# A change to a kernel

A Trainium2 kernel in raw Bass. Each change is traced through the code before it is run; then its result is given, and at the end why.

## The inputs

From the reference program:

~~~python
kernel_name = 'mk_vit_tower_cls_d4_tok_img768_r4_af86bf'
~~~

The reference program's inputs, by name, type and shape:

~~~text
x: float32 [64, 64, 64, 3]
cls_tok: float32 [1, 1, 192]
L0_tok_W: float32 [768, 192]
L0_tok_b: float32 [192]
L0_tok_pos_emb: float32 [16, 192]
L0_attn_qkv_w: float32 [576, 192]
L0_attn_qkv_b: float32 [576]
L0_attn_proj_w: float32 [192, 192]
L0_attn_proj_b: float32 [192]
L0_attn_q_norm_w: float32 [16]
L0_attn_k_norm_w: float32 [16]
L0_ffn_norm1_w: float32 [192]
L0_ffn_w_qkv: float32 [192, 1152]
L0_ffn_w_out: float32 [768, 192]
L0_ffn_norm2_w: float32 [192]
L0_ffn_w_router: float32 [192, 16]
L0_ffn_w_gate_up: float32 [16, 192, 768]
L0_ffn_w_down: float32 [16, 384, 192]
L1_attn_A_real: float32 [192, 64]
L1_attn_A_imag: float32 [192, 64]
L1_attn_B_mat: float32 [192, 64]
L1_attn_C_mat: float32 [192, 64]
L1_attn_log_delta: float32 [192]
L1_ffn_w1: float32 [768, 192]
L1_ffn_b1: float32 [768]
L1_ffn_alpha_w1: float32 [768]
L1_ffn_alpha_a1: float32 [192]
L1_ffn_w2: float32 [192, 768]
L1_ffn_b2: float32 [192]
L1_ffn_alpha_w2: float32 [192]
L1_ffn_alpha_a2: float32 [768]
L2_attn_qkv_w: float32 [576, 192]
L2_attn_qkv_b: float32 [576]
L2_attn_qkv_B: float32 [576, 192]
L2_attn_proj_w: float32 [192, 192]
L2_attn_proj_b: float32 [192]
L2_attn_proj_B: float32 [192, 192]
L2_ffn_moe0_W1: float32 [192, 768]
L2_ffn_moe0_b1: float32 [768]
L2_ffn_moe0_W2: float32 [768, 192]
L2_ffn_moe0_b2: float32 [192]
L2_ffn_A1_W: float32 [5, 192, 768]
L2_ffn_A1_b: float32 [5, 768]
L2_ffn_A2_W: float32 [5, 768, 192]
L2_ffn_A2_b: float32 [5, 192]
L2_ffn_G_W: float32 [6, 192, 2]
L2_ffn_mids: int32 [64]
L3_attn_sp_w: float32 [16, 192]
L3_attn_sp_b: float32 [16]
L3_attn_in_w: float32 [576, 192]
L3_attn_in_b: float32 [576]
L3_attn_out_w: float32 [192, 192]
L3_attn_out_b: float32 [192]
L3_attn_qw: float32 []
L3_ffn_Wg: float32 [192, 4]
L3_ffn_bg: float32 [4]
L3_ffn_W1: float32 [4, 192, 768]
L3_ffn_b1: float32 [4, 768]
L3_ffn_W2: float32 [4, 768, 192]
L3_ffn_b2: float32 [4, 192]
~~~

## The kernel

This version passes the check below. Parts that the changes do not touch are left out, as marked.

~~~python
from contextlib import ExitStack
import numpy as np
import concourse.bass as bass
from concourse import mybir
from concourse.alu_op_type import AluOpType as ALU
F32 = mybir.dt.float32
BF16 = mybir.dt.bfloat16
I32 = mybir.dt.int32
U32 = mybir.dt.uint32
ACT = mybir.ActivationFunctionType
AX_X = mybir.AxisListType.X
B = 64
# ... lines 13 to 16 left out
HD = 96
# ... lines 18 to 20 left out
NC = 4
IC = B // NC
CW = IC * N
# ... lines 24 to 32 left out
FF = 768
# ... lines 34 to 45 left out
class Env:
    def __init__(self, nc, ctx):
        self.nc, self.ctx, self.of_stage = nc, ctx, []
    def sb(self, name, shape, dt=F32):
        return self.ctx.enter_context(self.nc.sbuf_tensor(name, shape, dt))
    def keep_sem(self, name):
        return self.ctx.enter_context(self.nc.semaphore(name))
    def sem(self, name):
        self.of_stage.append(self.nc.alloc_semaphore(name))
        return self.of_stage[-1]
    def idle_products(self, n, bank):
        for _ in range(n):
            self.nc.tensor.matmul(self.ps[bank], self.ident, self.con[:, 0:512], start=True, stop=True)
# ... lines 59 to 62 left out
def cols(env, name):
    a, n = COLS[name]
    return env.vec[:, a:a + n]
def chunk(ap3, c):
    return ap3[:, :, c * CW:(c + 1) * CW]
class Norm:
    def __init__(self, env, name, x, done, counts, var_banks=(1,) * NC):
        self.env, self.x, self.done, self.counts, self.var_banks = env, x, done, counts, var_banks
# ... lines 71 to 77 left out
    def mean(self, pe, c):
        if c > 0:
            pe.wait_ge(self.centred, c)
        for v in range(c - 1, -1, -1):
            if self.var_banks[v] == 0:
                pe.wait_ge(self.log_var, v + 1)
                break
        pe.wait_ge(self.done, self.counts[c])
        nc, env = self.env.nc, self.env
        for a in range(2):
            last = nc.tensor.matmul(env.ps[0][0:HD, 0:CW], env.mean_w, chunk(env.h, c)[:, a], start=a == 0, stop=a == 1)
        last.then_inc(self.mean_ready, 1)
    def centre(self, dve, c):
        nc, env = self.env.nc, self.env
        dve.wait_ge(self.mean_ready, c + 1)
        nc.vector.tensor_tensor(chunk(self.x, c), chunk(env.h, c), env.ps[0][0:HD, None, 0:CW].broadcast_to([HD, 2, CW]),
                                ALU.subtract).then_inc(self.centred, 1)
    def square(self, act, c):
        nc, env = self.env.nc, self.env
        act.wait_ge(self.centred, c + 1)
        if c >= 2:
            act.wait_ge(self.var_ready, c - 1)
        nc.scalar.activation(env.sq[:, c % 2], chunk(self.x, c), ACT.Square).then_inc(self.squared, 1)
    def var(self, pe, c):
        nc, env = self.env.nc, self.env
        pe.wait_ge(self.squared, c + 1)
        if c > 0:
            pe.wait_ge(self.log_var, c)
        for a in range(2):
            last = nc.tensor.matmul(env.ps[self.var_banks[c]][0:HD, 0:CW], env.mean_w, env.sq[:, c % 2, a], start=a == 0, stop=a == 1)
        last.then_inc(self.var_ready, 1)
    def rstd(self, act, c):
        nc, env = self.env.nc, self.env
        act.wait_ge(self.var_ready, c + 1)
        if c >= 2:
            act.wait_ge(self.ready, c - 1)
        nc.scalar.activation(env.rs[:, c % 2], env.ps[self.var_banks[c]][0:HD, 0:CW], ACT.Ln, bias=env.ln_eps[0:HD, :]).then_inc(self.log_var, 1)
        act.wait_ge(self.log_var, c + 1)
        nc.scalar.activation(env.rs[:, c % 2], env.rs[:, c % 2], ACT.Exp, scale=-0.5).then_inc(self.rstd_ready, 1)
    def scale(self, dve, c):
        nc, env = self.env.nc, self.env
        dve.wait_ge(self.rstd_ready, c + 1)
        nc.vector.tensor_tensor(chunk(self.x, c), chunk(self.x, c), env.rs[:, c % 2, None, :].broadcast_to([HD, 2, CW]),
                                ALU.mult).then_inc(self.ready, 1)
    def overlapped(self, first, second, engine, start, stop=NC, begun=False):
        for c in range(start, stop):
            if c > start or not begun:
                first(engine, c)
            if c > start:
                second(engine, c - 1)
        second(engine, stop - 1)
class Weights:
    def __init__(self, env, region, name, dram):
        self.env, self.region, self.name, self.dram = env, region, name, dram
        self.allocate()
    def sb(self, n, shape, dt=F32):
        return self.region.enter_context(self.env.nc.sbuf_tensor(f"{self.name}_{n}", shape, dt))
    def sem(self, n):
        return self.env.keep_sem(f"{self.name}_{n}")
# ... lines 137 to 153 left out
        self.wv, self.wo = self.sb("wv", [HD, 2, KVH * WD]), self.sb("wo", [128, QH // 2, D])
        self.w_in = self.sem("w_in")
    def load(self, sp):
        for n, w in (("wq", self.wq), ("wk", self.wk), ("wv", self.wv), ("wo", self.wo)):
            sp.dma_start(w[:], self.dram[n]).then_inc(self.w_in, 16)
class QuantisedWeights(Weights):
    def allocate(self):
        NF = FF // 128
        self.w1, self.w2 = self.sb("w1", [HD, 2, FF]), self.sb("w2", [128, NF, D])
        self.rows = self.sb("rows", [(FF + D) // HD, HD])
        self.a1r, self.a2r = self.sb("a1r", [HD, FF]), self.sb("a2r", [128, D])
        self.m1r, self.m2r = self.sb("m1r", [128, D]), self.sb("m2r", [128, FF])
# ... lines 166 to 171 stand in the diff
        d = self.dram
        sp.dma_start(self.rows[0:FF // HD], d["aw1"].rearrange("o (p f) -> (o p) f", f=HD)).then_inc(self.rows_in, 16)
        sp.dma_start(self.rows[FF // HD:], d["aw2"].rearrange("o (p f) -> (o p) f", f=HD)).then_inc(self.rows_in, 16)
        sp.dma_start(self.w1[:], d["w1"]).then_inc(self.w_in, 16)
        sp.dma_start(self.w2[:], d["w2"]).then_inc(self.w_in, 16)
        sp.dma_start(self.m1r[:], d["aa1"].broadcast_to([128, D])).then_inc(self.m_in, 16)
        sp.dma_start(self.m2r[:], d["aa2"].broadcast_to([128, FF])).then_inc(self.m_in, 16)
class ClassWeights(Weights):
    def allocate(self):
        self.w1, self.w2 = self.sb("w1", [HD, 6, 2, FF]), self.sb("w2", [128, 6, FF // 128, D])
        self.gw = self.sb("gw", [HD, 2, NCLS, 2])
        self.gw_in, self.w_in = self.sem("gw_in"), [self.sem(f"w{i}_in") for i in range(6)]
# ... lines 184 to 201 left out
class ExpertWeights(Weights):
    def allocate(self):
        up, down = self.dram["up"], self.dram["down"]
        self.E, rows = up.shape[0], up.shape[1]
        self.wu = self.sb("wu", [rows, self.E, 2, up.shape[3]])
        self.wd = self.sb("wd", [128, self.E, down.shape[1] // 128, D])
        self.w_in = [self.sem(f"w{e}_in") for e in range(self.E)]
    def load(self, sp):
        for e in range(self.E):
            sp.dma_start(self.wu[:, e], self.dram["up"][e]).then_inc(self.w_in[e], 16)
            sp.dma_start(self.wd[:, e], self.dram["down"][e].rearrange("(j p) f -> p j f", p=128)).then_inc(self.w_in[e], 16)
def complex_product(link, V, out_re, out_im, a_re, a_im, b_re, b_im, tmp):
    link(V.tensor_tensor(out_re, a_re, b_re, ALU.mult))
    link(V.tensor_tensor(tmp, a_im, b_im, ALU.mult))
    link(V.tensor_tensor(out_re, out_re, tmp, ALU.subtract))
# ... lines 217 to 219 left out
class Response:
    def __init__(self, env, region, dram):
        nc = env.nc
        def sb(n, shape):
            return region.enter_context(nc.sbuf_tensor("response_" + n, shape, F32))
        self.env, self.prm_dram = env, dram["prm"]
# ... lines 226 to 232 left out
    def on_scalar(self, act):
        nc, d, t = self.env.nc, self.d, self.t
        act.wait_ge(self.dve_step, 2)
        nc.scalar.activation(d[:, :, 1], d[:, :, 0], ACT.Exp, scale=-1.0).then_inc(self.act_step, 1)
# ... lines 237 to 243 left out
    def on_vector(self, dve):
        nc, d, t, prm = self.env.nc, self.d, self.t, self.prm
        V = nc.vector
        ld = cols(self.env, "s1_ld")[0:HD, :]
        C1, C2 = 6.28125, 0.0019353071795864769
        steps = [0]
        def link(ins):
            steps[0] += 1
            ins.then_inc(self.dve_step, 1)
            dve.wait_ge(self.dve_step, steps[0])
# ... lines 254 to 284 left out
        V, t, y, z, tw, sq, prm = self.env.nc.gpsimd, self.t, self.y, self.z, self.tw, self.sq, self.prm
        def link(ins):
            self.steps += 1
            ins.then_inc(self.pool_step, 1)
            pool.wait_ge(self.pool_step, self.steps)
# ... lines 290 to 327 left out
def stage_tokens(env, patches, w, pos, response, ahead=()):
    nc = env.nc
    with ExitStack() as ctx:
# ... lines 331 to 338 left out
        ln = Norm(env, "tok_ln", env.x, placed, [2 * (c + 1) for c in range(NC)])
        block = ctx.enter_context(nc.Block())
        @block.sync
        def _(sp):
            sp.dma_start(ws[:], w).then_inc(w_in, 16)
            for c in range(NC):
                sp.dma_start(px[:, c], patches[c]).then_inc(px_in[c], 16)
            sp.wait_ge(zero_ready, 1)
            sp.dma_start(env.x_slots.rearrange("(t p) f -> p t f", p=128), zero[:, None, :].broadcast_to([128, MOE_TILES, D]))\
                .then_inc(env.slots_zero, 16)
            for weights in ahead:
                weights.load(sp)
            sp.wait_ge(env.slots_zero, 16)
        @block.scalar
        def _(act):
            act.preload_act_table_set("natural_log_exp_and_others")
            act.dma_start(env.vec[:], env.vec_dram).then_inc(env.vec_in, 16)
            act.dma_start(posb[:], pos).then_inc(pos_in, 16)
            act.dma_start(response.prm[:], response.prm_dram).then_inc(response.prm_in, 16)
            act.dma_start(env.con[:], env.con_dram).then_inc(env.con_in, 16)
            act.wait_ge(env.vec_in, 16)
            c3 = cols(env, "cls")[0:HD, :]
            nc.scalar.activation(env.h4[:, :, :, 0], c3[:, :, None].broadcast_to([HD, 2, B]), ACT.Copy).then_inc(cls_in, 1)
            response.on_scalar(act)
            act.preload_act_table_set("natural_log_exp_and_others")
            act.wait_ge(eps_ready, 1)
            ln.overlapped(ln.square, ln.rstd, act, 0)
        @block.gpsimd
        def _(pool):
            pool.memset(zero[:], 0.0).then_inc(zero_ready, 1)
            pool.memset(env.ln_eps[:], LN_EPS)
            pool.memset(env.rms_eps[:], RMS_EPS).then_inc(eps_ready, 1)
            response.on_pool(pool, 0)
# ... lines 372 to 414 left out
def stage_narrow_attention(env, name, weights, rms=False, quantum=False, response=None, ahead=()):
    nc = env.nc
    x, ps = env.x, env.ps
    HP = HN + 1 if quantum else HN
    with ExitStack() as ctx:
        def sb(n, shape, dt=F32):
            return ctx.enter_context(nc.sbuf_tensor(name + "_" + n, shape, dt))
        def sem(n):
            return env.sem(name + "_" + n)
# ... lines 424 to 445 left out
        if quantum:
# ... lines 447 to 451 left out
            xt = sb("xt", [4 * N, 2, 2, 2, HD])
# ... lines 453 to 463 left out
        pt_ready, pt_evicted, ctx_ready, ct_scaled, ct_turned, ctx_evicted, added = (
            sem(n) for n in ("pt_ready", "pt_evicted", "ctx_ready", "ct_scaled", "ct_turned", "ctx_evicted", "added"))
        ln = Norm(env, name + "_ln", x, added, [2 * (c + 1) for c in range(NC)], var_banks=(0,) * NC)
        block = ctx.enter_context(nc.Block())
        NT = 4
        @block.sync
        def _(sp):
            for w in ahead:
                w.load(sp)
        @block.tensor
        def _(pe):
# ... lines 475 to 569 left out
            def weigh(g):
# ... lines 571 to 574 left out
                if g >= 1 and g % GPC == 0:
                    pe.wait_ge(added, 2 * (g // GPC - 1) + 1)
# ... lines 577 to 692 left out
        def _(act):
            pre = name
            def take(c, t):
# ... lines 696 to 704 left out
                bias = cols(env, pre + ("_kb" if is_k else "_qb"))[0:HD, m:m + 1]
                nc.scalar.activation(dst, ps[2 + m][0:HD, 0:CW], ACT.Identity, bias=bias).then_inc(qk_evicted, 1)
# ... lines 707 to 711 left out
            def take_states():
                for m in range(2):
                    act.wait_ge(s_proj, m + 1)
                    nc.scalar.activation(st[:, m, 0:CW], ps[6 + m][:, 0:CW], ACT.Identity,
                                         bias=cols(env, name + ("_spb", "_spbx")[m])).then_inc(s_taken, 1)
# ... lines 717 to 726 left out
            def square_overlaps(g):
# ... lines 728 to 730 left out
                nc.scalar.activation(osq[:, g % 2].rearrange("p f e k -> p (f e k)"), ps[4][:, 2 * HN * N:2 * HN * N + 4 * N],
                                     ACT.Square, scale=HW ** 0.25).then_inc(ov_squared, 1)
            def head_rms(t):
# ... lines 734 to 736 left out
                nc.scalar.activation(rrs[:, t % 2], ps[0][0:HD, 0:CW], ACT.Ln, bias=env.rms_eps[0:HD, :]).then_inc(head_log, 1)
                act.wait_ge(head_log, t + 1)
                nc.scalar.activation(rrs[:, t % 2], rrs[:, t % 2], ACT.Exp, scale=-0.5).then_inc(head_rstd, 1)
            def take_values(g):
                for f in range(GI // 2):
# ... lines 742 to 745 left out
                    nc.scalar.activation(vt[:, g % 2, 2 * f:2 * f + 2].rearrange("p i a f -> p (i a f)"),
                                         ps[5 + n % 2][0:HH * N, 0:4 * HD], ACT.Copy).then_inc(vt_evicted, 1)
                if quantum:
# ... lines 749 to 752 left out
                    nc.scalar.activation(xt[:, g % 2].rearrange("p f a d -> p (f a d)"), ps[5 + n % 2][0:4 * N, 0:4 * HD],
                                         ACT.Copy).then_inc(vt_evicted, 1)
            def exponent(g):
                act.wait_ge(shifted, g + 1)
                nc.scalar.activation(p[:, g % 2], p[:, g % 2], ACT.Exp, scale=HW ** -0.5).then_inc(expd, 1)
            def take_weights(g):
# ... lines 759 to 761 left out
                nc.scalar.activation(pt[:, g % 2].rearrange("p a b -> p (a b)"), ps[7][0:HH * N, 0:512], ACT.Copy).then_inc(pt_evicted, 1)
            def take_fidelities(c):
# ... lines 764 to 766 left out
                nc.scalar.activation(qt[:, :, :, 0:QR], ps[0][0:4 * N, :].rearrange("p (g f q) -> p g f q", g=GPC, f=2)[:, :, :, 0:QR],
                                     ACT.Copy).then_inc(qt_moved, 1)
            def take_context(g):
# ... lines 770 to 773 left out
                for a in range(2):
                    o = (g % GPC) * GW
                    bias, scale = (gated_b[:, 0, a:a + 1], gate[0:HD, 1:2]) if quantum else (cols(env, pre + "_vb")[0:HD, a:a + 1], 1.0)
                    src = ps[7][0:HD, 256 * a:256 * (a + 1)].rearrange("p (i s) -> p i s", s=SLOT)[:, :, 0:N]
                    nc.scalar.activation(cx[:, c % 2, a, o:o + GW].rearrange("p (i n) -> p i n", n=N), src, ACT.Identity,
                                         bias=bias, scale=scale).then_inc(ctx_evicted, 1)
            act.preload_act_table_set("natural_log_exp_and_others")
            if quantum:
                act.wait_ge(gate_in, 16)
                nc.scalar.activation(gate[:, 0:1], gate[:, 0:1], ACT.Exp, scale=-1.0).then_inc(gate_step, 1)
# ... lines 784 to 977 left out
class Rms:
    def __init__(self, env, name, src, dst, w, bank, ready_src=None, per_chunk=1):
        self.bank = env.ps[bank]
        self.env, self.src, self.dst, self.w, self.ready_src, self.per_chunk = env, src, dst, w, ready_src, per_chunk
# ... lines 982 to 986 left out
    def square(self, act, c):
        nc, env = self.env.nc, self.env
        if self.ready_src is not None:
            act.wait_ge(self.ready_src, self.per_chunk * (c + 1))
        if c >= 2:
            act.wait_ge(self.mean_ready, c - 1)
        nc.scalar.activation(self.sq[:, c % 2], chunk(self.src, c), ACT.Square).then_inc(self.squared, 1)
    def mean(self, pe, c):
        nc, env = self.env.nc, self.env
        pe.wait_ge(self.squared, c + 1)
        if c > 0:
            pe.wait_ge(self.log_mean, c)
        for a in range(2):
            last = nc.tensor.matmul(self.bank[0:HD, 0:CW], env.mean_w, self.sq[:, c % 2, a], start=a == 0, stop=a == 1)
        last.then_inc(self.mean_ready, 1)
    def factor(self, act, c):
        nc, env = self.env.nc, self.env
# ... lines 1004 to 1009 left out
    def scale(self, dve, c):
        nc = self.env.nc
        dve.wait_ge(self.factor_ready, c + 1)
        for a in range(2):
            nc.vector.scalar_tensor_tensor(chunk(self.dst, c)[:, a], chunk(self.src, c)[:, a], self.w[0:HD, a:a + 1],
                                           self.rs[:, c % 2], ALU.mult, ALU.mult).then_inc(self.ready, 1)
def stage_wide_attention(env, name, weights, ahead=()):
    nc = env.nc
    x, x2, ps = env.x, env.x2, env.ps
# ... lines 1019 to 1025 left out
    with ExitStack() as ctx:
        def sb(n, shape, dt=F32):
            return ctx.enter_context(nc.sbuf_tensor(name + "_" + n, shape, dt))
        def sem(n):
            return env.sem(name + "_" + n)
# ... lines 1031 to 1044 left out
        added = sem("added")
# ... lines 1046 to 1058 left out
        block = ctx.enter_context(nc.Block())
        @block.sync
        def _(sp):
            for w in ahead:
                w.load(sp)
# ... lines 1064 to 1246 left out
        def _(pool):
# ... lines 1248 to 1261 left out
            for c in range(NC):
                if c + 1 < NC:
                    turn(c + 1)
                pool.wait_ge(added, 2 * c + 2)
                nc.gpsimd.tensor_tensor(chunk(env.h, c), chunk(env.h, c), chunk(x, c), ALU.add).then_inc(h_added, 1)
            pool.wait_ge(h_added, NC)
        @block.vector
        def _(dve):
# ... lines 1270 to 1289 left out
            def shift(g):
# ... lines 1291 to 1298 left out
                nc.vector.tensor_tensor(s[:], s[:], mx[:, :, :, None].broadcast_to([R, 2, GI, KC]), ALU.subtract).then_inc(shifted, 1)
# ... lines 1300 to 1320 left out
            for c in range(NC):
# ... lines 1322 to 1343 left out
                for m in range(2):
                    dve.wait_ge(out_ready, 2 * c + m + 1)
                    xc = chunk(x, c)[:, m]
                    nc.vector.tensor_tensor(xc, ps[2 + m][0:HD, 0:CW], xc, ALU.add).then_inc(added, 1)
            n2.scale(dve, NC - 1)
            dve.wait_ge(n2.ready, 2 * NC)
def stage_routed_ffn(env, name, router, experts, src, E, K, TL, norm_out, load_experts=False):
    nc = env.nc
    ps = env.ps
# ... lines 1353 to 1362 left out
    with ExitStack() as ctx:
        def sb(n, shape, dt=F32):
            return ctx.enter_context(nc.sbuf_tensor(name + "_" + n, shape, dt))
        def sem(n):
            return env.sem(name + "_" + n)
# ... lines 1368 to 1370 left out
        before = sb("before", [RT, NR + 1, E])
# ... lines 1372 to 1396 left out
        x_turned, x_moved, up_ready, acted, hid_ready, h_turned, h_moved, down_ready, y_moved = (
            sem(n) for n in ("x_turned", "x_moved", "up_ready", "acted", "hid_ready", "hid_turned", "hid_moved", "down_ready", "y_moved"))
        y_back = [sem(f"y{t}_back") for t in range(NR)]
        summed, weighed, out_turned, added = sem("share_summed"), sem("weighed"), sem("out_turned"), sem("added")
        ones_ready = sem("ones_ready")
        ln = Norm(env, name + "_ln", env.x, added, [-(-(c + 1) * CW // RT) for c in range(NC)])
# ... lines 1403 to 1407 left out
        block = ctx.enter_context(nc.Block())
# ... lines 1409 to 1424 left out
        def _(sp):
            if load_experts:
                experts.load(sp)
            for e in range(E):
                sp.wait_ge(w_in[e], 32)
                sp.sem_inc(w_ready, 1)
        @block.tensor
        def _(pe):
# ... lines 1433 to 1455 left out
            def up(i, p):
# ... lines 1457 to 1459 left out
                for u in range(2):
# ... lines 1461 to 1468 left out
                    last.then_inc(up_ready, 1)
# ... lines 1470 to 1481 left out
            def down(i, p):
                e = expert(i)
                pe.wait_ge(h_moved, i * HF + HF)
                wait(pe, y_moved, i)
                for j in range(NH):
                    last = nc.tensor.matmul(ps[7][:, 0:D], hidt[:, p, j], wd[:, bass.ds(e, 1), j, :].rearrange("p e f -> p (e f)"),
                                            start=j == 0, stop=j == NH - 1)
                last.then_inc(down_ready, 1)
# ... lines 1490 to 1510 left out
            for t in range(NR):
# ... lines 1512 to 1515 left out
                if t >= 4:
                    pe.wait_ge(added, t - 3)
# ... lines 1518 to 1525 left out
        def _(act):
            for b in range(-(-NR // 2)):
# ... lines 1528 to 1530 left out
                nc.scalar.activation(xtok[0:n, 2 * b:2 * b + w].rearrange("p t d -> p (t d)"), ps[1 + b][0:n, 0:w * D], ACT.Copy).then_inc(xt_moved, 1)
# ... lines 1532 to 1536 left out
            def move_x(i, p, more):
                act.wait_ge(x_turned, i + 1)
                wait(act, up_ready, i * 2 - 2)
                nc.scalar.activation(xf[0:HD, p].rearrange("p a r -> p (a r)"), ps[0][0:HD, 0:2 * RT], ACT.Copy).then_inc(x_moved, 1)
                if more:
                    load_x(i + 2, p)
            def nonlinear(i, p):
                for u in range(1 if top2 else 2):
                    act.wait_ge(up_ready, i * 2 + (u + 1))
# ... lines 1546 to 1548 left out
                    else:
                        wait(act, h_turned, i * HF - HF)
                        nc.scalar.activation(hid[:, p, u * BW:(u + 1) * BW], ps[2 + 2 * p + u][:, 0:BW], ACT.Gelu).then_inc(acted, 1)
            def move_hidden(i, p):
                for f in range(HF):
                    act.wait_ge(h_turned, i * HF + (f + 1))
                    wait(act, down_ready, i - 1)
                    nc.scalar.activation(hidt[:, p, 3 * f:3 * f + 3].rearrange("p j r -> p (j r)"),
                                         ps[(1, 6)[(p * HF + f) % 2]][:, 0:BW], ACT.Copy).then_inc(h_moved, 1)
# ... lines 1558 to 1599 left out
        def _(dve):
            V = nc.vector
            steps = [0]
            def link(ins):
                steps[0] += 1
                ins.then_inc(chain, 1)
                dve.wait_ge(chain, steps[0])
# ... lines 1607 to 1628 left out
            if top2:
                V.tensor_tensor(pr[:], lg[:], over(r0), ALU.subtract).then_inc(exp_in, 1)
# ... lines 1631 to 1692 left out
            def gate(i, p):
                dve.wait_ge(acted, i + 1)
                dve.wait_ge(up_ready, i * 2 + 2)
                wait(dve, h_turned, i - 1)
                V.tensor_tensor(hid[:, p], ps[3 + 2 * p][:, 0:BW], gs[:, p], ALU.mult).then_inc(hid_ready, 1)
            def move_y(i, p):
                dve.wait_ge(down_ready, i + 1)
# ... lines 1700 to 1714 left out
            def add(t):
                dve.wait_ge(out_turned, t + 1)
                hc = env.h[:, :, t * RT:t * RT + rows(t)]
                V.tensor_tensor(hc, hc, ps[2 + t % 4][0:HD, 0:2 * RT].rearrange("p (a r) -> p a r", a=2)[:, :, 0:rows(t)], ALU.add)\
                    .then_inc(added, 1)
# ... lines 1720 to 1736 left out
            dve.wait_ge(added, NR)
def stage_convolution(env, name, quant, ahead=()):
    nc = env.nc
    x, ps = env.x, env.ps
# ... lines 1741 to 1743 left out
    NF = FF // 128
    with ExitStack() as ctx:
        def sb(n, shape, dt=F32):
            return ctx.enter_context(nc.sbuf_tensor(name + "_" + n, shape, dt))
        def sem(n):
            return env.sem(name + "_" + n)
        work = [(0, j) for j in range(N)] + [(1, j) for j in range(J1, N)]
        diag = sb("diag", [HD, len(work), HD])
        w1, w2, q1, q2, a1r, a2r = quant.w1, quant.w2, quant.q1, quant.q2, quant.a1r, quant.a2r
        mean1, mean2, inv1, inv2, s1, s2 = quant.mean1, quant.mean2, quant.inv1, quant.inv2, quant.s1, quant.s2
        diag_ready, conv_ready, tapped, final = sem("diag_ready"), sem("conv_ready"), sem("tapped"), sem("final")
        divided = sem("divided")
        inverted, inverse_out, mean_step, quant_step = sem("steps_inverted"), sem("inverse_out"), sem("mean_step"), sem("quant_step")
        ln = Norm(env, name + "_ln", x, final, [2 * (c + 1) for c in range(NC)])
        block = ctx.enter_context(nc.Block())
        @block.sync
        def _(sp):
            quant.load(sp)
            sp.wait_ge(inverted, 1)
            sp.dma_start(quant.inverse_dram.rearrange("(p f) -> p f", f=HD), quant.rows[:]).then_inc(inverse_out, 16)
            sp.wait_ge(inverse_out, 16)
            sp.dma_start(a1r[:], quant.inverse_dram[None, 0:FF].broadcast_to([HD, FF])).then_inc(quant.inverse_in, 16)
            sp.dma_start(a2r[:], quant.inverse_dram[None, FF:FF + D].broadcast_to([128, D])).then_inc(quant.inverse_in, 16)
            for w in ahead:
                w.load(sp)
        @block.tensor
        def _(pe):
# ... lines 1771 to 1780 left out
            ln.mean(pe, 0)
            convolve(3)
            ln.mean(pe, 1)
            ln.var(pe, 0)
            ln.overlapped(ln.mean, ln.var, pe, 1, begun=True)
        @block.scalar
        def _(act):
            for n, (a, j) in enumerate(work):
                nc.scalar.activation(diag[:, n], env.ident[0:HD, 0:HD], ACT.Copy, scale=env.taps[:, a, j:j + 1]).then_inc(diag_ready, 1)
            ln.overlapped(ln.square, ln.rstd, act, 0)
        @block.gpsimd
        def _(pool):
            pool.wait_ge(quant.w_in, 32)
            pool.wait_ge(quant.inverse_in, 32)
            for w, r, shape in ((w1, a1r, [HD, 2, FF]), (w2, a2r, [128, NF, D])):
                nc.gpsimd.tensor_tensor(w[:], w[:], r[:, None, :].broadcast_to(shape), ALU.mult).then_inc(divided, 1)
            pool.wait_ge(divided, 2)
        @block.vector
        def _(dve):
            V = nc.vector
            dve.wait_ge(quant.rows_in, 32)
            V.reciprocal(quant.rows[:], quant.rows[:]).then_inc(inverted, 1)
            n = 0
            for j in range(J1):
                for b in range(2):
                    im = slice(b * B // 2, (b + 1) * B // 2)
# ... lines 1807 to 1812 left out
            def add(c):
                dve.wait_ge(conv_ready, c + 1)
                hc = chunk(env.h, c)[:, 0]
                V.tensor_tensor(hc, hc, ps[4 + c][0:HD, 0:CW], ALU.add).then_inc(final, 1)
                hl = env.h4[:, 1, c * IC:(c + 1) * IC, J1:]
                V.tensor_tensor(hl, hl, ps[4 + c][0:HD, CW:CW + LATE].rearrange("p (b n) -> p b n", b=IC), ALU.add).then_inc(final, 1)
            add(0)
            add(1)
            steps = [0]
            def link(ins):
                steps[0] += 1
                ins.then_inc(mean_step, 1)
                dve.wait_ge(mean_step, steps[0])
            dve.wait_ge(quant.m_in, 32)
            V.reduce_sum(mean2[:], quant.m2r[:], AX_X)
            link(V.reduce_sum(mean1[:], quant.m1r[:], AX_X))
            V.tensor_scalar(mean2[:], mean2[:], 1.0 / FF, None, ALU.mult)
            link(V.tensor_scalar(mean1[:], mean1[:], 1.0 / D, None, ALU.mult))
            V.reciprocal(inv1[:], mean1[:])
# ... lines 1832 to 1846 stand in the diff
            ln.overlapped(ln.centre, ln.scale, dve, 1, begun=True)
def stage_quantised_ffn(env, name, weights):
# ... lines 1849 to 1968 stand in the diff
    x4 = x[:, :, :].rearrange("p a (b n) -> p a b n", n=N)
    NF = FF // 128
    NPT = N - NCLS
    PI = 32
    NPS = B // PI
    PW = PI * NPT
    XW = NCLS * B
    with ExitStack() as ctx:
        def sb(n, shape, dt=F32):
            return ctx.enter_context(nc.sbuf_tensor(name + "_" + n, shape, dt))
        def sem(n):
            return env.sem(name + "_" + n)
        w1, w2, gw, gw_in, w_in = weights.w1, weights.w2, weights.gw, weights.gw_in, weights.w_in
# ... lines 1982 to 1984 left out
        hp = sb("hp", [128, 2, NF, PW])
        hx = sb("hx", [128, 2, NF, NCLS, B])
        wy = sb("wy", [HD, 2, 2, NCLS, B])
        gw_spread, z_ready, z1_moved, gates_ready = (sem(n) for n in ("gw_spread", "z_ready", "z1_moved", "gates_ready"))
        up_ready, gelu_ready, down_ready, patch_added = (sem(n) for n in ("up_ready", "gelu_ready", "down_ready", "patch_added"))
        pair_ready, gated, pair_added = sem("pair_ready"), sem("gated"), sem("pair_added")
        ln = Norm(env, name + "_ln", x, pair_added, [4] * NC)
        block = ctx.enter_context(nc.Block())
        ups = [(0, slice(2 * a, 2 * a + 2)) for a in range(3)] + [(1, slice(a, NCLS, 2)) for a in range(2)]
        downs = [(1, slice(2 * e, 2 * e + 2)) for e in range(3)] + [(0, slice(e, NCLS, 2)) for e in range(2)]
        NU = NPS * NF
        @block.sync
        def _(sp):
            for w in ahead:
                w.load(sp)
        @block.tensor
        def _(pe):
            def up(s):
                for f in range(NF):
                    n = s * NF + f
                    if n >= 2:
                        pe.wait_ge(gelu_ready, n - 1)
                    for a in range(2):
                        last = nc.tensor.matmul(ps[2 + n % 2][:, 0:PW], w1[:, 0, a, f * 128:(f + 1) * 128],
                                                x4[:, a, s * PI:(s + 1) * PI, NCLS:N], start=a == 0, stop=a == 1)
                    last.then_inc(up_ready, 1)
            def down(s):
                pe.wait_ge(gelu_ready, NF * (s + 1))
                for m in range(2):
                    for f in range(NF):
                        last = nc.tensor.matmul(ps[4 + 2 * s + m][0:HD, 0:PW], w2[:, 0, f, m * HD:(m + 1) * HD], hp[:, s, f],
                                                start=f == 0, stop=f == NF - 1)
                    last.then_inc(down_ready, 1)
            pe.wait_ge(w_in[0], 32)
            up(0)
            up(1)
            down(0)
# ... lines 2022 to 2027 left out
            down(1)
            n = NU
            for e, (member, pos) in enumerate(ups):
                pe.wait_ge(w_in[1 + e], 32)
                w = B * len(range(NCLS)[pos])
                for f in range(NF):
                    pe.wait_ge(gelu_ready, n - 1)
# ... lines 2035 to 2037 left out
                    last.then_inc(up_ready, 1)
                    n += 1
            pe.wait_ge(gelu_ready, n)
            pe.wait_ge(patch_added, 2 * NPS)
            for member in (1, 0):
                for m in range(2):
                    for e, (mem, pos) in enumerate(downs):
# ... lines 2045 to 2047 left out
                        for f in range(NF):
                            last = nc.tensor.matmul(to, w2[:, 1 + e, f, m * HD:(m + 1) * HD], hx[:, member, f, pos],
                                                    start=f == 0, stop=f == NF - 1)
# ... lines 2051 to 2053 left out
        def _(act):
            act.wait_ge(gw_in, 16)
            nc.scalar.activation(gwx[:].rearrange("p a n g d -> p (a n g) d"),
                                 gw[:].rearrange("p a n g -> p (a n g)")[:, :, None].broadcast_to([HD, 4 * NCLS, HD]), ACT.Copy).then_inc(gw_spread, 1)
            for n in range(NU):
                act.wait_ge(up_ready, n + 1)
                s, f = n // NF, n % NF
                nc.scalar.activation(hp[:, s, f], ps[2 + n % 2][:, 0:PW], ACT.Gelu, bias=cols(env, name + "_pb1")[:, f:f + 1]).then_inc(gelu_ready, 1)
            act.wait_ge(z_ready, 1)
            nc.scalar.activation(z1[:].rearrange("p n b -> p (n b)"), ps[1][0:HD, 0:XW], ACT.Copy).then_inc(z1_moved, 1)
            n = NU
            for e, (member, pos) in enumerate(ups):
                w = B * len(range(NCLS)[pos])
                for f in range(NF):
                    act.wait_ge(up_ready, n + 1)
                    nc.scalar.activation(hx[:, member, f, pos], ps[2 + n % 2][:, 0:w].rearrange("p (n b) -> p n b", b=B), ACT.Gelu,
                                         bias=cols(env, f"{name}_eb1{e}")[:, f:f + 1]).then_inc(gelu_ready, 1)
# ... lines 2071 to 2074 left out
        def _(dve):
            V = nc.vector
            for s in range(NPS):
                for m in range(2):
                    dve.wait_ge(down_ready, 2 * s + m + 1)
                    hc = env.h4[:, m, s * PI:(s + 1) * PI, NCLS:N]
                    V.scalar_tensor_tensor(hc, ps[4 + 2 * s + m][0:HD, 0:PW].rearrange("p (b n) -> p b n", n=NPT),
                                           cols(env, name + "_pb2")[0:HD, m:m + 1], hc, ALU.add, ALU.add).then_inc(patch_added, 1)
# ... lines 2083 to 2105 left out
ROUND = 1.5 * 2.0 ** 23
QLO, QHI = -8.0, 7.0
# ... lines 2108 to 2162 left out
        env = Env(nc, ctx)
        env.h = env.sb("h", [HD, 2, T])
        env.h4 = env.h[:, :, :].rearrange("p a (b n) -> p a b n", n=N)
        env.x = env.sb("x", [HD, 2, T])
        env.x2 = env.sb("x2", [HD, 2, T])
        env.taps = env.sb("taps", [HD, 2, N])
        env.sq = env.sb("ln_sq", [HD, 2, 2, CW])
        env.rs = env.sb("ln_rs", [HD, 2, CW])
        env.ln_eps = env.sb("ln_eps", [128, 1])
        env.rms_eps = env.sb("rms_eps", [128, 1])
        env.vec = env.sb("vec", [128, d["vec"].shape[1]])
        env.vec_dram = d["vec"]
        env.vec_in = env.keep_sem("vec_in")
        env.con = env.sb("con", [128, con_n])
        env.con_dram = d["con"]
        env.con_in = env.keep_sem("con_in")
# ... lines 2179 to 2181 left out
        env.mean_w, env.head_mask, env.head_mean, env.ident = con("mean_w", HD), con("head_mask", HD), con("head_mean", HD), con("ident", 128)
        env.ones, env.image_mask, env.conj = con("ones", 128), con("image_mask", 128), con("conj", 128)
        env.slot_sum = con("slot_sum", 128)
        env.earlier, env.valid, env.tile_no = con("earlier", 128), con("valid", 128), con("tile_no", 1)
        env.x_slots = nc.dram_tensor("x_slots", (MOE_TILES * 128, D), F32).ap()
        env.y_slots = nc.dram_tensor("y_slots", (MOE_TILES * 128, D), F32).ap()
        env.slots_zero = env.keep_sem("slots_zero")
        env.cos, env.sin, env.causal = con("cos", 128), con("sin", 128), con("causal", QH // 2 * N)
        env.psall = ctx.enter_context(nc.psum_tensor("banks", [128, 8, 512], F32))
        env.ps = [env.psall[:, i, :] for i in range(8)]
# ... lines 2192 to 2231 left out
            def _(sp):
                sp.dma_start(out, env.h[:]).then_inc(stored, 16)
                sp.wait_ge(stored, 16)
# ... lines 2235 to 2276 left out
    for n, bias, out in (("a2", g["L2_attn_qkv_b"], g["L2_attn_proj_b"]), ("a3", g["L3_attn_in_b"], g["L3_attn_out_b"])):
# ... lines 2278 to 2303 left out
~~~

## The check

Each version is built for the chip and then run in the instruction-level simulator with its race detector on. The run must end, and the outputs must be finite and agree with the reference within bounds. A version can fail by a data race, a semaphore race, a deadlock, NaN or inf, wrong values, a read of memory that it has not written, or a refusal by the build. The simulator fills memory that was never written with NaN and refuses most reads of bytes that still belong to an earlier tile.

## Change 1, to the kernel above

~~~diff
--- before.py
+++ after.py
@@ -166,6 +166,7 @@
         self.q1, self.q2 = self.sb("q1", [HD, 2, FF], BF16), self.sb("q2", [128, NF, D], BF16)
         self.mean1, self.mean2, self.inv1, self.inv2 = (self.sb(n, [128, 1]) for n in ("mean1", "mean2", "inv1", "inv2"))
         self.s1, self.s2 = self.sb("s1", [128, NF]), self.sb("s2", [HD, 2])
+        self.limit, self.low, self.high = (self.sb(n, [128, 1]) for n in ("limit", "low", "high"))
         self.w_in, self.rows_in, self.m_in, self.inverse_in = (self.sem(n) for n in ("w_in", "rows_in", "m_in", "inverse_in"))
         self.inverse_dram = self.env.nc.dram_tensor(self.name + "_inverse", (FF + D,), F32).ap()
     def load(self, sp):
@@ -1832,15 +1833,17 @@
             V.reciprocal(inv2[:], mean2[:])
             V.tensor_scalar(s1[:], cols(env, "f1_aw1"), mean1[:, 0:1], None, ALU.mult)
             link(V.tensor_scalar(s2[:], cols(env, "f1_aw2")[0:HD, :], mean2[0:HD, 0:1], None, ALU.mult))
+            link(V.tensor_scalar(quant.limit[:], inv2[:], -10.0, None, ALU.mult))
+            link(V.scalar_tensor_tensor(quant.limit[:], inv2[:], 10.0, quant.limit[:], ALU.mult, ALU.max))
+            V.tensor_scalar(quant.low[:], quant.limit[:], -1.0, QLO, ALU.mult, ALU.max)
+            link(V.tensor_scalar(quant.high[:], quant.limit[:], QHI, None, ALU.min))
             ln.centre(dve, 0)
             add(2)
             for i, (w, q) in enumerate(((w1, q1), (w2, q2))):
                 dve.wait_ge(divided, i + 1)
                 V.tensor_scalar(w[:], w[:], QHI, QLO, ALU.min, ALU.max).then_inc(quant_step, 1)
-                dve.wait_ge(quant_step, 2 * i + 1)
-                V.tensor_scalar(w[:], w[:], ROUND, None, ALU.add).then_inc(quant_step, 1)
-                dve.wait_ge(quant_step, 2 * i + 2)
-                V.tensor_scalar(q[:], w[:], ROUND, None, ALU.subtract)
+                dve.wait_ge(quant_step, i + 1)
+                V.tensor_scalar(q[:], w[:], ROUND, ROUND, ALU.add, ALU.subtract)
             ln.centre(dve, 1)
             ln.scale(dve, 0)
             add(3)
@@ -1849,120 +1852,141 @@
     nc = env.nc
     x, ps = env.x, env.ps
     NF = FF // 128
+    HALF = NF // 2
     with ExitStack() as ctx:
         def sb(n, shape, dt=F32):
             return ctx.enter_context(nc.sbuf_tensor(name + "_" + n, shape, dt))
         def sem(n):
             return env.sem(name + "_" + n)
         q1, q2, inv1, inv2, s1, s2 = weights.q1, weights.q2, weights.inv1, weights.inv2, weights.s1, weights.s2
-        xt = sb("xt", [HD, 2, CW])
+        low, high = weights.low, weights.high
+        xt = sb("xt", [HD, 2, 2, CW])
         xq = sb("xq", [HD, 2, 2, CW], BF16)
         g = sb("g", [128, 2, NF, CW])
         gq = sb("gq", [128, 2, NF, CW], BF16)
-        y = sb("y", [HD, 2, 2, CW])
-        qstep, gstep = sem("x_quant_step"), sem("g_quant_step")
-        up_ready, gelu_ready, down_ready, y_ready, added = (sem(n) for n in ("up_ready", "gelu_ready", "down_ready", "y_ready", "added"))
-        ln = Norm(env, name + "_ln", x, added, [c + 1 for c in range(NC)], var_banks=(0, 0, 1, 1))
+        x_scaled, x_step, g_step, biased = sem("x_scaled"), sem("x_quant_step"), sem("g_quant_step"), sem("biased")
+        up_ready, gelu_ready, down_ready, added = (sem(n) for n in ("up_ready", "gelu_ready", "down_ready", "added"))
+        ln = Norm(env, name + "_ln", x, added, [2 * (c + 1) for c in range(NC)], var_banks=(3, 6, 7, 3))
         block = ctx.enter_context(nc.Block())
         @block.tensor
         def _(pe):
-            def up(c):
-                pe.wait_ge(qstep, 3 * (c + 1))
-                for f in range(NF):
-                    n = c * NF + f
-                    if n >= 3:
-                        pe.wait_ge(gelu_ready, n - 2)
-                    for a in range(2):
-                        last = nc.tensor.matmul(ps[1 + n % 3][:, 0:CW], q1[:, a, f * 128:(f + 1) * 128], xq[:, c % 2, a], start=a == 0, stop=a == 1)
-                    last.then_inc(up_ready, 1)
-            def down(c):
-                pe.wait_ge(gstep, 4 * (c + 1))
-                if c >= 2:
-                    pe.wait_ge(y_ready, 2 * (c - 1))
+            def up(c, f):
+                pe.wait_ge(x_step, 2 * (c + 1))
+                n = c * NF + f
+                if n >= 2:
+                    pe.wait_ge(gelu_ready, n - 1)
+                for a in range(2):
+                    last = nc.tensor.matmul(ps[1 + n % 2][:, 0:CW], q1[:, a, f * 128:(f + 1) * 128], xq[:, c % 2, a], start=a == 0, stop=a == 1)
+                last.then_inc(up_ready, 1)
+            def down(c, half):
+                pe.wait_ge(g_step, 6 * c + 3 * (half + 1))
+                if c > 0:
+                    pe.wait_ge(added, 2 * c)
                 for m in range(2):
-                    for f in range(NF):
-                        last = nc.tensor.matmul(ps[4 + 2 * (c % 2) + m][0:HD, 0:CW], q2[:, f, m * HD:(m + 1) * HD], gq[:, c % 2, f],
+                    for f in range(half * HALF, (half + 1) * HALF):
+                        last = nc.tensor.matmul(ps[4 + m][0:HD, 0:CW], q2[:, f, m * HD:(m + 1) * HD], gq[:, c % 2, f],
                                                 start=f == 0, stop=f == NF - 1)
-                    last.then_inc(down_ready, 1)
-            up(0)
+                    if half == 1:
+                        last.then_inc(down_ready, 1)
+            env.idle_products(2, 7)
+            for f in range(NF):
+                up(0, f)
             for c in range(NC):
                 if c + 1 < NC:
-                    up(c + 1)
-                if c >= 2:
-                    ln.mean(pe, c - 2)
-                down(c)
-                if c >= 2:
-                    ln.var(pe, c - 2)
-            ln.overlapped(ln.mean, ln.var, pe, NC - 2)
+                    for f in range(HALF):
+                        up(c + 1, f)
+                if c >= 1:
+                    ln.mean(pe, c - 1)
+                if c + 1 < NC:
+                    for f in range(HALF, NF):
+                        up(c + 1, f)
+                down(c, 0)
+                down(c, 1)
+                if c >= 1:
+                    ln.var(pe, c - 1)
+            env.idle_products(1, 1)
+            ln.mean(pe, NC - 1)
+            env.idle_products(2, 1)
+            ln.var(pe, NC - 1)
         @block.scalar
         def _(act):
+            def scale_x(c):
+                if c >= 2:
+                    act.wait_ge(x_step, 2 * (c - 1))
+                nc.scalar.activation(xt[:, c % 2], chunk(x, c), ACT.Copy, scale=inv1[0:HD, 0:1]).then_inc(x_scaled, 1)
+            def bias_h(c):
+                for m in range(2):
+                    hm = chunk(env.h, c)[:, m]
+                    nc.scalar.activation(hm, hm, ACT.Identity, bias=cols(env, name + "_b2")[0:HD, m:m + 1]).then_inc(biased, 1)
             def gelu(c):
                 for f in range(NF):
                     n = c * NF + f
                     act.wait_ge(up_ready, n + 1)
                     if c >= 2 and f == 0:
-                        act.wait_ge(gstep, 4 * (c - 1))
-                    nc.scalar.activation(g[:, c % 2, f], ps[1 + n % 3][:, 0:CW], ACT.Gelu, bias=cols(env, name + "_b1")[:, f:f + 1],
+                        act.wait_ge(g_step, 6 * (c - 1))
+                    nc.scalar.activation(g[:, c % 2, f], ps[1 + n % 2][:, 0:CW], ACT.Gelu, bias=cols(env, name + "_b1")[:, f:f + 1],
                                          scale=s1[:, f:f + 1]).then_inc(gelu_ready, 1)
-            def out(c):
-                for m in range(2):
-                    act.wait_ge(down_ready, 2 * c + m + 1)
-                    if c >= 2:
-                        act.wait_ge(added, c - 1)
-                    nc.scalar.activation(y[:, c % 2, m], ps[4 + 2 * (c % 2) + m][0:HD, 0:CW], ACT.Identity,
-                                         bias=cols(env, name + "_b2")[0:HD, m:m + 1], scale=s2[:, m:m + 1]).then_inc(y_ready, 1)
-            gelu(0)
+            scale_x(0)
+            scale_x(1)
+            bias_h(0)
             for c in range(NC):
+                gelu(c)
+                if c + 2 < NC:
+                    scale_x(c + 2)
                 if c + 1 < NC:
-                    gelu(c + 1)
-                if c == 2:
-                    act.preload_act_table_set("natural_log_exp_and_others")
-                out(c)
-                if c >= 2:
-                    ln.square(act, c - 2)
-                    ln.rstd(act, c - 2)
-            ln.overlapped(ln.square, ln.rstd, act, NC - 2)
-        @block.gpsimd
-        def _(pool):
-            for c in range(NC):
-                pool.wait_ge(y_ready, 2 * (c + 1))
-                nc.gpsimd.tensor_tensor(chunk(env.h, c), chunk(env.h, c), y[:, c % 2], ALU.add).then_inc(added, 1)
-            pool.wait_ge(added, NC)
+                    bias_h(c + 1)
+                if 1 <= c < NC - 1:
+                    ln.square(act, c - 1)
+            act.preload_act_table_set("natural_log_exp_and_others")
+            ln.rstd(act, 0)
+            ln.rstd(act, 1)
+            ln.square(act, 2)
+            ln.rstd(act, 2)
+            ln.square(act, 3)
+            ln.rstd(act, 3)
         @block.vector
         def _(dve):
             V = nc.vector
             def quant_x(c):
-                if c >= 1:
-                    dve.wait_ge(qstep, 3 * c)
-                V.tensor_scalar(xt[:], chunk(x, c), inv1[0:HD, 0:1], QHI, ALU.mult, ALU.min).then_inc(qstep, 1)
-                dve.wait_ge(qstep, 3 * c + 1)
-                V.tensor_scalar(xt[:], xt[:], QLO, ROUND, ALU.max, ALU.add).then_inc(qstep, 1)
-                dve.wait_ge(qstep, 3 * c + 2)
+                dve.wait_ge(x_scaled, c + 1)
+                V.tensor_scalar(xt[:, c % 2], xt[:, c % 2], QHI, QLO, ALU.min, ALU.max).then_inc(x_step, 1)
+                dve.wait_ge(x_step, 2 * c + 1)
                 if c >= 2:
                     dve.wait_ge(up_ready, NF * (c - 1))
-                V.tensor_scalar(xq[:, c % 2], xt[:], ROUND, None, ALU.subtract).then_inc(qstep, 1)
-            def quant_g(c):
-                gc = g[:, c % 2]
-                dve.wait_ge(gelu_ready, NF * (c + 1))
-                V.tensor_scalar(gc, gc, 10.0, -10.0, ALU.min, ALU.max).then_inc(gstep, 1)
-                dve.wait_ge(gstep, 4 * c + 1)
-                V.tensor_scalar(gc, gc, inv2[:, 0:1], QHI, ALU.mult, ALU.min).then_inc(gstep, 1)
-                dve.wait_ge(gstep, 4 * c + 2)
-                V.tensor_scalar(gc, gc, QLO, ROUND, ALU.max, ALU.add).then_inc(gstep, 1)
-                dve.wait_ge(gstep, 4 * c + 3)
+                V.tensor_scalar(xq[:, c % 2], xt[:, c % 2], ROUND, ROUND, ALU.add, ALU.subtract).then_inc(x_step, 1)
+            def quant_g(c, half):
+                part = slice(half * HALF, (half + 1) * HALF)
+                gc, n = g[:, c % 2, part], 6 * c + 3 * half
+                dve.wait_ge(gelu_ready, NF * c + HALF * (half + 1))
+                V.tensor_scalar(gc, gc, inv2[:, 0:1], low[:, 0:1], ALU.mult, ALU.max).then_inc(g_step, 1)
+                dve.wait_ge(g_step, n + 1)
+                V.tensor_scalar(gc, gc, high[:, 0:1], ROUND, ALU.min, ALU.add).then_inc(g_step, 1)
+                dve.wait_ge(g_step, n + 2)
                 if c >= 2:
                     dve.wait_ge(down_ready, 2 * (c - 1))
-                V.tensor_scalar(gq[:, c % 2], gc, ROUND, None, ALU.subtract).then_inc(gstep, 1)
+                V.tensor_scalar(gq[:, c % 2, part], gc, ROUND, None, ALU.subtract).then_inc(g_step, 1)
+            def add(c):
+                dve.wait_ge(biased, 2 * (c + 1))
+                for m in range(2):
+                    dve.wait_ge(down_ready, 2 * c + m + 1)
+                    hm = chunk(env.h, c)[:, m]
+                    V.scalar_tensor_tensor(hm, ps[4 + m][0:HD, 0:CW], s2[:, m:m + 1], hm, ALU.mult, ALU.add).then_inc(added, 1)
             quant_x(0)
             quant_x(1)
             for c in range(NC):
-                quant_g(c)
+                quant_g(c, 0)
+                quant_g(c, 1)
+                if c >= 1:
+                    ln.centre(dve, c - 1)
                 if c + 2 < NC:
                     quant_x(c + 2)
-                if c >= 2:
-                    ln.centre(dve, c - 2)
-                    ln.scale(dve, c - 2)
-            ln.overlapped(ln.centre, ln.scale, dve, NC - 2)
+                if c == NC - 1:
+                    ln.scale(dve, 0)
+                    ln.scale(dve, 1)
+                add(c)
+            ln.scale(dve, NC - 2)
+            ln.centre(dve, NC - 1)
+            ln.scale(dve, NC - 1)
 def stage_class_ffn(env, name, weights, ahead=()):
     nc = env.nc
     x, ps = env.x, env.ps
~~~

### Trace

1. The hunks, in order.
 - QuantisedWeights: three new fp32 [128, 1] tensors, `limit`, `low`, `high`.
 - stage_convolution, vector: four instructions that fill them, chained on `mean_step`. The weight rounding is fused, and `quant_step` now rises once per weight.
 - stage_quantised_ffn, set-up: `HALF`; `xt` becomes double-buffered, `y` goes; semaphores `x_scaled`, `x_step`, `g_step`, `biased`; `added` counts 2 per chunk; variance banks (3, 6, 7, 3).
 - Tensor: `up(c, f)` on banks 1 and 2 (three banks before), `down(c, half)` on banks 4 and 5, idle products on banks 7 and 1, new positions of mean and var.
 - Scalar: `scale_x`, `bias_h`, `gelu`, with squares inside the loop and all `rstd` after it.
 - GpSimd: block removed.
 - Vector: new `quant_x`, `quant_g`, `add`, and a new order.

2. Limits. `limit = inv2 * -10`, linked, then `max(inv2 * 10, limit)`, linked: this gives |10 * inv2|. `low = max(-limit, -8)` and `high = min(limit, 7)`. Is `inv2` complete before it is read? Its reciprocal precedes the linked `s2` instruction on VectorE, which the Trainium skill describes as a strict FIFO, and the link waits for `s2`. `low` is unlinked, but `high` follows it and is linked. The consumers lie in the next stage's block. The two pointer scalars `inv2[:, 0:1], low[:, 0:1]` share fp32, which the engine's single scalar dtype register requires.

3. Fused rounding. `V.tensor_scalar(q[:], w[:], ROUND, ROUND, ALU.add, ALU.subtract)` relies on an fp32 result between the two operations; the Trainium skill gives fp32 as VectorE's internal format, so the sum still rounds to an integer. The waits are 1 for i=0 and 2 for i=1, against increments of 1 each. The counts meet.

4. Space. `xt` grows by 2 * CW floats and `y` releases 4 * CW, so the stage shrinks; the three [128, 1] tensors are small.

5. First trips of the new FFN. NF = 768 // 128 = 6, HALF = 3, NC = 4, so n runs 0 to 23.
 ACT issues scale_x(0), scale_x(1), bias_h(0). DVE runs quant_x(0) and quant_x(1), bringing `x_step` to 4. PE runs up(0, 0..5): n=2 waits `gelu_ready` 1, n=5 waits 4. ACT is in gelu(0), so these arrive.
 PE trip c=0: up(1, 0..5), n=6..11, with waits 5..10. The wait of 7 at n=8 needs gelu n=6, that is gelu(1, 0). Before it ACT runs scale_x(2), whose wait `x_step >= 2` is met, and bias_h(1), which has no wait. So gelu(1, 0) runs.
 down(0, 0) waits `g_step` 3 and down(0, 1) waits 6, both supplied by quant_g(0, 0) and quant_g(0, 1). quant_x(2) waits `x_scaled` 3 and `up_ready` 6, both met. add(0) waits `biased` 2 and `down_ready` 1, 2; `added` becomes 2. Trip 0 completes.

6. PE trip c=1. The order is `for f in range(HALF): up(c + 1, f)`, then `ln.mean(pe, c - 1)`, so up(2, 0), up(2, 1), up(2, 2), then mean(0).
 - up(2, 0): n=12, `x_step >= 6` (quant_x(2) gives it), `gelu_ready >= 11`.
 - up(2, 1): n=13, `gelu_ready >= 12`, which is the end of gelu(1).
 - up(2, 2): n=14, `pe.wait_ge(gelu_ready, n - 1)` with value 13, so the thirteenth gelu, n=12, which is gelu(2, 0).
 Can ACT reach gelu(2, 0) while PE stands at up(2, 2)?

7. ACT trip c=1: gelu(1) brings `gelu_ready` to 12. scale_x(3) waits `x_step >= 4`, met. bias_h(2) has no wait. Then `if 1 <= c < NC - 1: ln.square(act, c - 1)` calls square(0), which begins `act.wait_ge(self.centred, c + 1)`, that is centred >= 1. gelu(2) is in the next loop trip, behind this wait.
 `centred` is printed with one increment, in `centre`. DVE reaches centre(0) in its trip c=1 after quant_g(1, 1), which needs `gelu_ready` 12 and passes. centre(0) then does `dve.wait_ge(self.mean_ready, c + 1)`, mean_ready >= 1. `mean_ready` rises only in `mean`, and mean(0) is behind up(2, 2) on PE.

8. The circle closes: PE at up(2, 2) waits for gelu(2, 0); ACT at square(0) waits for centre(0); DVE at centre(0) waits for mean(0); mean(0) follows up(2, 2) in PE's stream. Could the tensor queue move mean(0) ahead? The Trainium skill allows only LDWEIGHTS to be pulled forward; matmuls stay in program order. Could another instruction raise `gelu_ready`? Its only increment in this stage is in `gelu`, one per f. At the stall it holds 12 and the wait asks 13, so no timing releases it.

9. Is the off-by-one real? Banks 1 and 2 alternate, so n=14 reuses n=12's bank and needs gelu 12 finished, count 13. The value in the code is what two banks demand; the old three-bank form asked only n - 2 = 12. The constant is therefore consistent, and the block stands.

10. Remaining places. `var(1)` at PE c=2 waits `log_var >= 1`, which ACT gives only after gelu(3). All 24 ups are issued by then, so that alone would not stall. The idle product on bank 1 follows down(3, 1), whose `g_step` 24 implies gelu count 24, so no reader remains. centre(c) overwrites the x chunk after quant_x(c) has seen `x_scaled` c + 1. The removed GpSimd add took its `y_ready` and `added` waits with it; the DVE `add` waits on `biased` and `down_ready` instead, and down(c) waits `added` 2 * c before it reuses banks 4 and 5.

11. Weighing. The arithmetic, operands, space and bank reuse close. The three-engine circle at PE's trip c=1 holds on every schedule and comes before any output is stored. The forecast is a deadlock in the quantised FFN, with PE at `gelu_ready >= 13`, ACT at `centred >= 1` and DVE at `mean_ready >= 1`.

Verdict before the run: it deadlocks (chance of passing: 3 in 100).

### Result

The version deadlocked.

~~~text
DeadlockException: Deadlock detected!
simulate(): machine quiescent with 20 timeline(s) still parked — deadlock:
  Core 0: PE waits for ACT, ACT waits for DVE, DVE waits for PE.
  The program has branches, so an instruction said to be still to come may never run.
  Core 0: PE is stuck at I-5420 (Matmult, kernel.py:1879): f1_gelu_ready (Sem142) is 12 and must be >= 13. ACT I-5581 (Activation, kernel.py:1927) would add 1, but comes 2 instructions after I-5578, where ACT is stuck; 11 more instructions would add to it.
  Core 0: ACT is stuck at I-5578 (Activation, kernel.py:100): f1_ln_centred (Sem146) is 0 and must be >= 1. DVE I-5679 (TensorTensor, kern
~~~

## Trying a fix

Steps 6 to 8 found this circle. PE's I-5420 is up(2, 2), with f1_gelu_ready 12 against 13; ACT's I-5578 is square(0), with f1_ln_centred 0 against 1. The DVE line is cut. Repair: issue only two ups, one per bank, before `ln.mean(pe, c - 1)`.

~~~diff
--- before.py
+++ after.py
@@ -1894,10 +1894,10 @@
             for c in range(NC):
                 if c + 1 < NC:
-                    for f in range(HALF):
+                    for f in range(2):
                         up(c + 1, f)
                 if c >= 1:
                     ln.mean(pe, c - 1)
                 if c + 1 < NC:
-                    for f in range(HALF, NF):
+                    for f in range(2, NF):
                         up(c + 1, f)
                 down(c, 0)
~~~

In trips 1 and 2 the two ups before mean need at most `gelu_ready` 12 and 18, reached before square(0) and square(1). Mean then frees centre, square and the next gelu, so up(2, 2) and up(3, 2) get 13 and 19. All 24 ups still run once, in the same order and banks. The tail closes too: var(1) needs rstd(0), which follows gelu(3). The remaining risk is a value error in the fused rounding or clamps that the deadlock hid. Chance of passing: 88 in 100.

The patched version passed the check.

The run confirms that two `up` products ahead of mean break the circle, and that the rounding and clamps pass as written; the patched version was not run on a chip. This cures the fault: the bank wait and all other waits stand. It gives up the third `up` ahead of `ln.mean(pe, c - 1)`, which could not run there while ACT's square stands before the next gelu. Placing mean before all the `up` calls is another place to mend (not run).

## Why change 1 failed

The deciding rule comes from the code: an instruction must not wait on work that later instructions of its own engine have to release. Before the change, ScalarE issued all of gelu(c + 1) before `ln.square(act, c - 2)`, so no `up` ahead of mean(c - 2) needed a gelu behind that square. The Trainium skill lets TensorE pull only weight loads forward and makes ScalarE and VectorE strict FIFO, so a chip would hang as well (not run).

The trace in hindsight. The forecast was right, and steps 6 to 8 decided it. Step 9's recount holds: the wait was what two banks demand, and the patched version keeps it. That version also passes with the same rounding, limits, banks and `added` waits of steps 2, 3 and 10, which closes those doubts for the simulator only. No decisive step rested on left-out lines.

To carry over. When a change moves work within a pipelined loop or cuts the buffers in rotation, list each engine's stream for one middle trip and check that the increment each wait asks for does not stand behind an instruction that waits, directly or through other engines, on a later instruction of the waiting engine.
